# A change to a kernel

A Trainium2 kernel in raw Bass. Each change is traced through the code before it is run; then its result is given, and at the end why.

## The inputs

The reference program's inputs, by name, type and shape:

~~~text
x: float32 [8, 512, 1024]
ctx_2048: float32 [8, 512, 1024]
g_xattn: float32 [1]
g_ffn: float32 [1]
L0_xattn_Wi: float32 [3072, 16]
L0_xattn_bi: float32 [16]
L0_xattn_Wf: float32 [3072, 16]
L0_xattn_bf: float32 [16]
L0_xattn_ln_scale: float32 [1024]
L0_ffn_router_w: float32 [16, 1024]
L0_ffn_gate_w: float32 [16, 1024, 512]
L0_ffn_up_w: float32 [16, 1024, 512]
L0_ffn_down_w: float32 [16, 512, 1024]
L0_ffn_shared_gate_w: float32 [1024, 1024]
L0_ffn_shared_up_w: float32 [1024, 1024]
L0_ffn_shared_down_w: float32 [1024, 1024]
~~~

## The kernel

This version passes the check below. Parts that the changes do not touch are left out, as marked.

~~~python
from contextlib import ExitStack
import numpy as np
import concourse.bass as bass
from concourse import mybir
from concourse.alu_op_type import AluOpType as ALU
P = 128
B, S, D = 8, 512, 1024
T = B * S
NH, DH = 16, 64
NE, FE, FS = 16, 512, 1024
KD = D // P
NCH = T // P
CPB = S // P
HV = DH + 1
HG = 4
NG = NH // HG
LN_EPS, H_EPS = 1e-5, 1e-6
MIN_TILES = 2
# ... lines 19 to 21 left out
PIECES = 12
GUP = 8
# ... lines 24 to 30 left out
def ge_apart(eng, past, *waits):
    for sem, n in waits:
        ge(eng, sem, n)
    eng.sem_inc(past, 1)
class Chain:
    def __init__(self, eng, sem):
        self.eng, self.sem, self.base, self.n = eng, sem, 0, 0
# ... lines 38 to 44 left out
    def link(self, ins):
        self.step(ins)
        self.settle()
def mix_block(nc, t, keep):
    f32, f32r, i32, u32 = mybir.dt.float32, mybir.dt.float32r, mybir.dt.int32, mybir.dt.uint32
    ACT, AX = mybir.ActivationFunctionType, mybir.AxisListType
    with ExitStack() as ctx:
        def sb(name, shape, dt=f32):
            return ctx.enter_context(nc.sbuf_tensor(name, shape, dt))
        def pb(name, shape, dt=f32):
            return ctx.enter_context(nc.psum_tensor(name, shape, dt))
        def sem(name):
            return ctx.enter_context(nc.semaphore(name))
        ident = keep["ident"]
        upper = sb("upper", [P, P])
        ones = sb("ones", [P, P])
        headsel = sb("headsel", [NH, P])
        headmask = sb("headmask", [NH, KD])
        w_gate = sb("w_gate", [P, 2 * KD, 2 * NH])
        gate_bias = sb("gate_bias", [P, 1])
        fold = sb("fold", [P, 2 * NH])
        rw = sb("rw", [P, KD, 2, NE], f32r)
        lns = sb("lns", [P, D])
        gx = sb("gx", [P, 2])
# ... lines 69 to 89 stand in the diff
        st1, mv1, rs1 = sb("st1", [P, 2, 6]), sb("mv1", [P, 2]), sb("rs1", [P, 2])
        st2, mv2, rs2 = sb("st2", [P, 2, 6]), sb("mv2", [P, 2]), sb("rs2", [P, 2])
        gparts = sb("gparts", [P, P])
# ... lines 93 to 104 left out
        hot_acc = keep["hot_acc"]
# ... lines 106 to 119 left out
        p_logit = p_small[:, 456:456 + 2 * NE]
        p_rank = p_small[:, 488:488 + NE]
        past = sem("past")
        scale_in = sem("scale_in")
        const_in, table_in, scat0, scat1 = sem("const_in"), sem("table_in"), sem("scat0"), sem("scat1")
        x_in = sem("x_in")
        ct_in = [sem(f"ct_in{n}") for n in range(2)]
        cv_in = [sem(f"cv_in{n}") for n in range(2)]
# ... lines 128 to 134 stand in the diff
        w_hi_rdy, w_split = sem("w_hi_rdy"), sem("w_split")
        pool_set, dve_set, act_set = sem("pool_set"), sem("dve_set"), sem("act_set")
        dve_steps, scaled_rdy = sem("dve_steps"), sem("scaled_rdy")
        var1, rs1_rdy, q_rdy = sem("var1"), sem("rs1_rdy"), sem("q_rdy")
        q_ps, q_sb, qs_sb = sem("q_ps"), sem("q_sb"), sem("qs_sb")
        xn_ps, xh_sb, xl_sb = sem("xn_ps"), sem("xh_sb"), sem("xl_sb")
        h_ps, hh_sb, hl_sb = sem("h_ps"), sem("hh_sb"), sem("hl_sb")
        gu_ps, tanh_rdy, silu_rdy, h_rdy = sem("gu_ps"), sem("tanh_rdy"), sem("silu_rdy"), sem("h_rdy")
        y_ps, z_rdy = sem("y_ps"), sem("z_rdy")
        gates_ps, gparts_rdy, absf_rdy, lnf_rdy = sem("gates_ps"), sem("gparts_rdy"), sem("absf_rdy"), sem("lnf_rdy")
        gt_ps, neg_g_rdy, rows_rdy, cols_ps, cols_rdy = (sem("gt_ps"), sem("neg_g_rdy"), sem("rows_rdy"),
# ... lines 146 to 149 left out
        sc_ps, c_rdy, u_ps, u_rdy, ds_ps, state_rdy = (
            sem("sc_ps"), sem("c_rdy"), sem("u_ps"), sem("u_rdy"), sem("ds_ps"), sem("state_rdy"))
        cen_rdy, sq_rdy, var_rdy, hrs_rdy, o_rdy, x1_rdy = (
            sem("cen_rdy"), sem("sq_rdy"), sem("var_rdy"), sem("hrs_rdy"), sem("o_rdy"), sem("x1_rdy"))
        var2, rs2_rdy, xn_rdy = sem("var2"), sem("rs2_rdy"), sem("xn_rdy")
        lg_ps, hot_rdy, rank_ps, pos_rdy = sem("lg_ps"), sem("hot_rdy"), sem("rank_ps"), sem("pos_rdy")
# ... lines 156 to 159 left out
        xn_rows = t["xn"].rearrange("(c p) d -> c p d", p=P)
        y_spare = t["y"].rearrange("(c p) d -> c p d", p=P)[MAX_TILES - SPARE:MAX_TILES]
        s_rows = t["s_row"].rearrange("(o k) s -> o k s", o=2)
        q_flat = q[:, :, :].rearrange("p h d -> p (h d)")
        sq_flat = sq[:, :, :].rearrange("p h d -> p (h d)")
        state_flat = state[:, :, :].rearrange("p k d -> p (k d)")
# ... lines 166 to 177 stand in the diff
        def schedule(eng, chain, stages, fori):
            def turn(b, j):
                for stage, part in TURN:
                    at = j + OFFSET[stage]
                    where = (b + at // CPB, at % CPB) if at // CPB else (b, at)
                    if isinstance(where[0], int) and not 0 <= where[0] < B:
                        continue
                    if stage in stages:
                        stages[stage](int(part), *where)
            for stage, part, j in AHEAD:
                if stage in stages:
                    stages[stage](part, 0, j)
            for j in range(CPB):
                turn(0, j)
            before = chain.n if chain else 0
            with fori(1, B - 1) as b:
                if chain:
                    chain.base = (b - 1) * chain.per
                for j in range(CPB):
                    turn(b, j)
                if chain:
                    assert chain.n - before == chain.per, (chain.n - before, chain.per)
            if chain:
                chain.base = (B - 3) * chain.per
            for j in range(CPB + 3):
                turn(B - 1, j)
# ... lines 204 to 223 left out
        def tr_before(stage, part, b, j):
# ... lines 225 to 228 left out
            while True:
# ... lines 230 to 232 left out
                stage, part = tr_turn[n]
                cj = at + OFFSET[stage]
                where = (b + cj // CPB, cj % CPB) if cj // CPB else (b, cj)
                if isinstance(b, int):
                    if b * CPB + at < 0:
                        return tr_done(*tr_ahead[-1][0:2], 0, tr_ahead[-1][2])
                    if not 0 <= where[0] < B:
                        continue
                return tr_done(stage, part, *where)
        def tr_done(stage, part, b, j):
            c = b * CPB + j
            if stage == "Q":
                return q_sb, 2 * c + part - 1
# ... lines 246 to 251 stand in the diff
        @block.sync
        def _(sp):
            def stage_x(part, b, j):
                c = b * CPB + j
                ge(sp, q_rdy, c)
                sp.dma_start(x[:, :], x_rows[c]).then_inc(x_in, 16)
# ... lines 258 to 260 left out
            def stage_t(part, b, j):
                c = b * CPB + j
                ge(sp, sc_ps, NG * (c - 1))
                sp.dma_start(ctx_t[:, j % 2], t["ctx_t"][c]).then_inc(ct_in[j % 2], 16)
            def stage_r(part, b, j):
                c = b * CPB + j
                ge(sp, z_out[j % 2], 16 * (2 * b + j // 2))
                if isinstance(c, int) and c < 2:
                    sp.wait_ge(w_split, PIECES - 1 + c)
                sp.dma_start(x1[:, j % 2, :], x_rows[c]).then_inc(x1_in[j % 2], 16)
# ... lines 271 to 280 left out
            def stage_w(part, b, j):
# ... lines 282 to 288 left out
            def stage_a(part, b, j):
# ... lines 290 to 310 left out
            def stage_f(part, b, j):
                c = b * CPB + j
                if part == 1 and j > 0:
# ... lines 314 to 316 left out
                    for o in range(2):
                        sp.dma_start(qs_t[DH * o:DH * o + DH, :, :].rearrange("p k s -> p (k s)"),
                                     s_rows[o].rearrange("k s -> (k s)").partition_broadcast(DH)).then_inc(sf_in, 16)
            def stage_e(part, b, j):
                c = b * CPB + j
                if part == 2:
                    ge(sp, xn_rdy, c + 1)
                    sp.dma_start(xn_rows[c], xn[:, :]).then_inc(xn_out, 16)
            def stage_j(part, b, j):
# ... lines 326 to 331 stand in the diff
            sp.dma_start(wv_raw, gate_rows[:, 2 * KD:3 * KD, :]).then_inc(const_in, 16)
            sp.wait_ge(dve_set, 5)
            sp.dma_start(gate_bias[0:2 * NH, :], t["gate_bias"].rearrange("(n o) -> n o", o=1)).then_inc(const_in, 16)
            sp.dma_start(rw_raw, t["rw"].rearrange("(k p) n -> p k n", p=P)).then_inc(const_in, 16)
            def load_scales():
# ... lines 337 to 340 left out
                sp.dma_start(t["lists"].rearrange("(p n) o -> p (n o)", p=P),
                             sq_flat[:, 0:(NE * CAP + P) // P].bitcast(i32)).then_inc(table_in, 16)
                for n in range(SPARE - NCH):
                    sp.dma_start(y_spare[NCH + n], x_rows[n]).then_inc(fill_in, 16)
            def stage_p(part, b, j):
# ... lines 346 to 354 stand in the diff
        def _(pool):
            nc.gpsimd.memset(sq_flat[:, 0:(NE * CAP + P) // P], 0.0).then_inc(pool_set, 1)
# ... lines 357 to 365 left out
            nc.gpsimd.affine_select(out=headmask[:, :], in_=headmask[:, :], compare_op=ALU.is_ge, fill=0.0,
                                    base=0, pattern=[[-2, KD]], channel_multiplier=1).then_inc(pool_set, 1)
            pool.wait_ge(pool_set, 8)
            nc.gpsimd.affine_select(out=headmask[:, :], in_=headmask[:, :], compare_op=ALU.is_ge, fill=0.0,
                                    base=1, pattern=[[2, KD]], channel_multiplier=-1).then_inc(pool_set, 1)
            nc.gpsimd.iota(tok_all[:, :], pattern=[[P, NCH]], base=0, channel_multiplier=1).then_inc(pool_set, 1)
            nc.gpsimd.iota(iota_e[:, :], pattern=[[1, NE]], base=0, channel_multiplier=0,
                           allow_small_or_imprecise_dtypes=True).then_inc(pool_set, 1)
            def stage_l(part, b, j):
# ... lines 375 to 377 left out
            def stage_a(part, b, j):
# ... lines 379 to 393 left out
            def stage_c(part, b, j):
# ... lines 395 to 398 left out
            def stage_d(part, b, j):
                c = b * CPB + j
                if part == 1:
# ... lines 402 to 404 left out
                    nc.gpsimd.tensor_tensor(sq_flat, sq_flat, lns[:, :], ALU.mult).then_inc(scaled_rdy, 1)
            def stage_e(part, b, j):
# ... lines 407 to 410 left out
                if part == 4:
                    if isinstance(c, int) and c == 0:
                        pool.wait_ge(table_in, 16)
                    ge(pool, pos_rdy, c + 1)
                    for k, done in ((0, scat0), (1, scat1)):
                        ge_apart(pool, past, (done, 16 * c))
                        nc.gpsimd.indirect_dma_start(
# ... lines 418 to 425 stand in the diff
            nc.scalar.activation(rw[:, :, 0, :], rw_raw, ACT.Copy).then_inc(act_set, 1)
            def stage_p(part, b, j):
                if turn_is_first(b, j):
# ... lines 429 to 431 left out
                    nc.scalar.activation(lns[:, :], lns[:, :], ACT.Copy, scale=gx[:, 0:1]).then_inc(act_set, 1)
                    nc.scalar.activation(keep["tgf"][:, :], gx[:, 1:2], ACT.Copy).then_inc(act_set, 1)
            def stage_w(part, b, j):
                if part > 0 and isinstance(b, int) and b == 0 and j < 2:
                    p = 6 * j + part - 1
                    act.wait_ge(wp_in[wp_slot(p)], wp_count(p))
                    nc.scalar.activation(w_hi[:, p, :], w_slot[wp_slot(p)], ACT.Copy).then_inc(w_hi_rdy, 1)
            def stage_q(part, b, j):
# ... lines 440 to 446 left out
            def stage_f(part, b, j):
# ... lines 448 to 451 left out
            def stage_n(part, b, j):
# ... lines 453 to 458 left out
            def stage_a(part, b, j):
# ... lines 460 to 481 left out
            def stage_b(part, b, j):
# ... lines 483 to 492 left out
            def stage_c(part, b, j):
                c = b * CPB + j
                if part == 1:
# ... lines 496 to 498 left out
                    nc.scalar.activation(sq[:, :, :], uc[:, j % 2, :, 0:DH], ACT.Square).then_inc(sq_rdy, 1)
            def stage_e(part, b, j):
# ... lines 501 to 504 left out
            def stage_u(part, b, j):
                c = b * CPB + j
                act.wait_ge(gu_ps, c + 1)
                ge(act, h_ps, c)
                nc.scalar.activation(th[:, :], p_g[:, :], ACT.Tanh, scale=0.5).then_inc(tanh_rdy, 1)
            def stage_h(part, b, j):
                c = b * CPB + j
# ... lines 512 to 518 stand in the diff
            chain = Chain(dve, dve_steps)
            chain.per = DVE_PER_BATCH
            step, settle, link = chain.step, chain.settle, chain.link
            nc.vector.memset(ones[:, :], 1.0).then_inc(dve_set, 1)
            nc.vector.memset(hot_acc[:, :], 0.0).then_inc(dve_set, 1)
            for n in range(2):
                nc.vector.memset(ctx_v[:, n, :, DH:HV], 1.0).then_inc(dve_set, 1)
# ... lines 526 to 528 left out
            nc.vector.tensor_reduce(out=headsel[:, 0:1], in_=idv[:, 0, :], axis=AX.X, op=ALU.add).then_inc(dve_set, 1)
            nc.vector.tensor_reduce(out=headsel[:, DH:DH + 1], in_=idv[:, 1, :], axis=AX.X, op=ALU.add).then_inc(dve_set, 1)
            nc.vector.tensor_reduce(out=fold[:, :], in_=ident[:, :].rearrange("p (g n) -> p n g", n=2 * NH), axis=AX.X, op=ALU.add).then_inc(dve_set, 1)
# ... lines 532 to 536 left out
            nc.vector.tensor_tensor(w_gate[:, KD:2 * KD, :], w_gate[:, KD:2 * KD, :], wv_raw, ALU.add).then_inc(dve_set, 1)
# ... lines 538 to 540 left out
            def stage_w(part, b, j):
# ... lines 542 to 546 left out
            def stage_l(part, b, j):
# ... lines 548 to 554 left out
            def stage_q(part, b, j):
# ... lines 556 to 561 left out
            def stage_a(part, b, j):
# ... lines 563 to 602 left out
            def stage_f(part, b, j):
# ... lines 604 to 609 left out
            def stage_s(part, b, j):
# ... lines 611 to 613 left out
            def stage_b(part, b, j):
# ... lines 615 to 624 left out
                if part == 4 and j < CPB - 1:
# ... lines 626 to 631 left out
                    for m in range(2):
                        half = state[:, 4 * m:4 * m + 4, :].rearrange("p j d -> p (j d)")
                        dve.wait_ge(ds_ps, 2 * n + m + 1)
                        if j > 0:
                            ins = nc.vector.tensor_tensor(half, half, p_u[m][:, 0:4 * HV], ALU.add)
                        else:
                            ins = nc.vector.tensor_copy(half, p_u[m][:, 0:4 * HV])
                        ins.then_inc(state_rdy, 1)
            def stage_c(part, b, j):
# ... lines 641 to 668 left out
            def stage_e(part, b, j):
# ... lines 670 to 720 left out
            def stage_n(part, b, j):
# ... lines 722 to 727 left out
            def stage_u(part, b, j):
                c = b * CPB + j
                dve.wait_ge(tanh_rdy, c + 1)
                nc.vector.scalar_tensor_tensor(out=th[:, :], in0=th[:, :], scalar=1.0, in1=p_g[:, :],
                                               op0=ALU.add, op1=ALU.mult).then_inc(silu_rdy, 1)
                dve.wait_ge(silu_rdy, c + 1)
                nc.vector.scalar_tensor_tensor(out=th[:, :], in0=th[:, :], scalar=0.5, in1=p_up[:, :],
                                               op0=ALU.mult, op1=ALU.mult).then_inc(h_rdy, 1)
# ... lines 736 to 740 left out
            def stage_j(part, b, j):
                c = b * CPB + j
                for n, p_y in enumerate((p_g, p_up)):
                    half = slice(512 * n, 512 * n + 512)
                    if isinstance(c, int) and c == 0:
                        dve.wait_ge(act_set, 4)
                    dve.wait_ge(y_ps, 2 * c + n + 1)
# ... lines 748 to 754 stand in the diff
            dve.wait_ge(rank_ps, NCH)
            dve.wait_ge(hot_rdy, NCH)
        @block.tensor
        def _(pe):
# ... lines 759 to 768 left out
            def stage_q(part, b, j):
# ... lines 770 to 774 left out
            def stage_n(part, b, j):
# ... lines 776 to 783 left out
            def stage_a(part, b, j):
# ... lines 785 to 813 left out
            def gate_up(part, b, j):
# ... lines 815 to 828 left out
            def stage_y(part, b, j):
                c = b * CPB + j
                n, first = (part - 1) // 2, (part - 1) % 2 == 0
# ... lines 832 to 869 left out
            def stage_b(part, b, j):
# ... lines 871 to 880 left out
                if part == 4:
                    if j < CPB - 1:
                        pe.wait_ge(ks_rdy, states_done(b, j) + 1)
                        for m in range(2):
# ... lines 885 to 890 left out
                            last.then_inc(ds_ps, 1)
            def stage_e(part, b, j):
                c = b * CPB + j
                if part == 3:
                    pe.wait_ge(xl_sb, 2 * c + 2)
                    pe.wait_ge(cols_rdy, 2 * capped(c + 4, NCH))
                    pe.wait_ge(dec_sb, decays_at_router(b, j))
                    for k in range(KD):
                        for a in range(2):
                            last = nc.tensor.matmul(p_logit, xt[:, a, k, :], rw[:, k, :, :].rearrange("p a e -> p (a e)"),
                                                    start=(k == 0 and a == 0), stop=(k == KD - 1 and a == 1))
                    last.then_inc(lg_ps, 1)
                if part == 4:
                    pe.wait_ge(hot_rdy, c + 1)
# ... lines 905 to 911 stand in the diff
        part = slice(shared_half * FE, (shared_half + 1) * FE)
        return t["sg"][:, part], t["su"][:, part], t["sd"][part, :]
    return tuple(t[n][bass.ds(e, 1)].rearrange("o a b -> (o a) b") for n in ("eg", "eu", "ed"))
def weights_in(eng, stage, matrices, which, done):
    places = (stage[:, 0:GUP, 0:FE], stage[:, 0:GUP, FE:D], stage[:, GUP:PIECES, :])
    for place, matrix, sem in zip(places[which], matrices[which], done):
        eng.dma_start(place, matrix.rearrange("(k p) f -> p k f", p=P)).then_inc(sem, 16)
def ffn_block(nc, t, keep):
    f32, f32r, i32 = mybir.dt.float32, mybir.dt.float32r, mybir.dt.int32
    ACT, AX = mybir.ActivationFunctionType, mybir.AxisListType
    with ExitStack() as ctx:
        tag = "b"
        def sb(name, shape, dt=f32):
            return ctx.enter_context(nc.sbuf_tensor(f"{name}_{tag}", shape, dt))
# ... lines 926 to 934 stand in the diff
        y = sb("y", [P, D])
        base_row = sb("base_row", [P, D])
        p_x = [ctx.enter_context(nc.psum_tensor(f"p_x{n}_{tag}", [P, 4, P], f32)) for n in range(2)]
        p_g = ctx.enter_context(nc.psum_tensor(f"p_g_{tag}", [P, FE], f32))
        p_up = ctx.enter_context(nc.psum_tensor(f"p_up_{tag}", [P, FE], f32))
# ... lines 940 to 960 stand in the diff
        y_ps, y_rdy, join_step, z_rdy = sem("y_ps"), sem("y_rdy"), sem("join_step"), sem("z_rdy")
        slot_now, slot_last = sb("slot_now", [P, 2], i32), sb("slot_last", [P, 2], i32)
# ... lines 963 to 972 stand in the diff
                body(i, i - 1, 0, None, False, "routed", False)
            with eng.Fori(1, NE) as e:
                begin = start(eng, e)
                body(begin, lambda: start(eng, e, 1), e, None, True, "routed", False)
                with eng.Fori(begin + 1, start(eng, e + 1)) as i:
# ... lines 978 to 985 left out
        def start(eng, e, less=0):
# ... lines 987 to 992 left out
        def _(sp):
            def load_weights(e):
                ge(sp, gu_split, GUP * e)
                weights_in(sp, stage, expert_weights(t, e, 1), slice(0, 2), (wg_in, wu_in))
                ge(sp, d_split, (PIECES - GUP) * e)
                weights_in(sp, stage, expert_weights(t, e, 1), slice(2, 3), (wd_in,))
            def store_routed(q):
                sp.wait_ge(y_rdy, 2 * q + 2)
                sp.dma_start(t["y"][bass.ds(q * P, P), :], y[:, :]).then_inc(y_out, 16)
            def load_base(c):
                ge(sp, z_rdy, c)
                sp.dma_start(base_row[:, :], base_rows[c]).then_inc(base_in, 16)
# ... lines 1005 to 1012 stand in the diff
                store_routed(i - 1)
            with sp.Fori(1, NE - 1) as e:
                store_routed(start(sp, e, 1))
                load_weights(e + 1)
                with sp.Fori(start(sp, e) + 1, start(sp, e + 1)) as i:
                    store_routed(i - 1)
            store_routed(start(sp, NE - 1, 1))
            load_weights(NE)
            with sp.Fori(start(sp, NE - 1) + 1, start(sp, NE)) as i:
                store_routed(i - 1)
            store_routed(start(sp, NE, 1))
            before = start(sp, NE)
# ... lines 1025 to 1030 stand in the diff
                load_x(c + 2)
                load_base(c)
                store_joined(c)
            for left in (4, 3, 2, 1):
                c = NCH - left
# ... lines 1036 to 1043 left out
            for n in range(2):
                half = slice(512 * n, 512 * n + 512)
                sp.wait_ge(last_z, n + 1)
                sp.dma_start(z_rows[NCH - 1][:, half], y[:, half]).then_inc(z_out, 16)
            sp.wait_ge(z_out, 16 * (NCH + 1))
        @block.gpsimd
        def _(pool):
            def rows_of(i, e, c, first):
                if c is None:
# ... lines 1053 to 1058 left out
                    pool.dma_start(idx[:, :], list_parts[bass.ds(part, 1)].rearrange("o p w -> (o p) w")
                                   ).then_inc(idx_in, 16)
                ge_apart(pool, past, (idx_in, 16 * i + 16 if c is None else 0), (xt_ps, i))
                if c is None:
                    nc.gpsimd.indirect_dma_start(
                        out=xg[:, :], out_offset=None, in_=t["xn"],
                        in_offset=bass.IndirectOffsetOnAxis(ap=idx[:, :], axis=0)).then_inc(x_in, 16)
                else:
                    pool.dma_start(xg[:, :], xn_rows[c]).then_inc(x_in, 16)
            first_tile = [0]
            list_parts = t["lists"].rearrange("(n p) w -> n p w", p=P)
# ... lines 1070 to 1075 stand in the diff
                    gather(c - 1, c)
            def gather(k, c):
                if isinstance(c, int) and c == 1:
                    own = start(pool, NE)
                    pool.wait_ge(y_out, 16 * own)
                    pool.wait_ge(slots_rdy, 1)
                ge_apart(pool, past, (z_rdy, k))
                fetch(k, c, slot_now, ((r0[:, :], r0_in), (r1[:, :], r1_in)))
            def fetch(k, c, slot, places):
                for m in range(2):
                    nc.gpsimd.tensor_copy(slot[:, m:m + 1], slot_i[:, bass.ds(2 * k + m, 1)]).then_inc(slot_step, 1)
                ge_apart(pool, past, (slot_step, 2 * c))
                for m, (r, done) in enumerate(places):
                    nc.gpsimd.indirect_dma_start(
                        out=r, out_offset=None, in_=t["y"],
                        in_offset=bass.IndirectOffsetOnAxis(ap=slot[:, m:m + 1], axis=0)).then_inc(done, 16)
# ... lines 1092 to 1096 left out
        def _(act):
            def split_gu(i, e):
                act.wait_ge(wg_in, 16 * e + 16)
                act.wait_ge(wu_in, 16 * e + 16)
                ge(act, gu_ps, i)
                for p in range(GUP):
                    nc.scalar.activation(w_hi[:, p, :], stage[:, p, :], ACT.Copy).then_inc(gu_hi, 1)
            def split_d(i, e, prev):
                act.wait_ge(wd_in, 16 * e + 16)
                if prev:
                    act.wait_ge(y_ps, 2 * i)
                for p in range(GUP, PIECES):
                    nc.scalar.activation(w_hi[:, p, :], stage[:, p, :], ACT.Copy).then_inc(d_hi, 1)
            def h_high(i):
                act.wait_ge(ht_ps, i)
                nc.scalar.activation(ht_hi[:, :, :], p_h[:, :, :], ACT.Copy).then_inc(ht_hi_rdy, 1)
            def x_high(i):
                act.wait_ge(xt_ps, i + 1)
                for n in range(2):
                    nc.scalar.activation(xt_hi[:, 4 * n:4 * n + 4, :], p_x[n][:, :, :], ACT.Copy).then_inc(xt_hi_rdy, 1)
            def y_left(q):
                ge(act, y_out, 16 * q)
                act.wait_ge(y_ps, 2 * q + 1)
                nc.scalar.activation(y[:, 0:512], p_y[0][:, :], ACT.Copy).then_inc(y_rdy, 1)
            def y_right(q):
# ... lines 1122 to 1128 stand in the diff
                if not (isinstance(i, int) and i < 2) and (c is None or isinstance(c, int) and c < 2):
                    y_right(q)
                if prev:
                    h_high(i)
                act.wait_ge(gu_ps, i + 1)
# ... lines 1134 to 1143 left out
        def _(dve):
            def split(p, sem_hi, n_hi, sem_lo):
                dve.wait_ge(sem_hi, n_hi)
                nc.vector.tensor_tensor(w_lo[:, p, :], stage[:, p, :], w_hi[:, p, :].bitcast(f32), ALU.subtract
                                        ).then_inc(sem_lo, 1)
            def split_gu(i, e):
# ... lines 1150 to 1156 stand in the diff
                    split(p, d_hi, (PIECES - GUP) * e + (p - GUP + 1), d_split)
            def h_low(i):
                dve.wait_ge(ht_hi_rdy, i)
                nc.vector.tensor_tensor(ht_lo[:, :, :], p_h[:, :, :], ht_hi[:, :, :].bitcast(f32), ALU.subtract
                                        ).then_inc(ht_rdy, 1)
            def x_low(i):
                for n in range(2):
                    dve.wait_ge(xt_hi_rdy, 2 * i + (n + 1))
                    nc.vector.tensor_tensor(xt_lo[:, 4 * n:4 * n + 4, :], p_x[n][:, :, :],
                                            xt_hi[:, 4 * n:4 * n + 4, :].bitcast(f32), ALU.subtract).then_inc(xt_rdy, 1)
            def silu_up(i):
                dve.wait_ge(tanh_rdy, i + 1)
                nc.vector.scalar_tensor_tensor(out=sg[:, :], in0=th[:, :], scalar=1.0, in1=p_g[:, :],
                                               op0=ALU.add, op1=ALU.mult).then_inc(silu_step, 1)
                dve.wait_ge(silu_step, i + 1)
                nc.vector.scalar_tensor_tensor(out=h[:, :], in0=sg[:, :], scalar=0.5, in1=p_up[:, :],
                                               op0=ALU.mult, op1=ALU.mult).then_inc(h_rdy, 1)
            def join(q, c):
                k = c - 1
                final = isinstance(c, int) and c == NCH
                near, far = last_r if final else (r0[:, :], r1[:, :])
                base = last_base if final else base_row[:, :]
                dve.wait_ge(*((last_base_in, 16) if final else (base_in, 16 * c)))
                dve.wait_ge(*((last_in[0], 16) if final else (r0_in, 16 * c)))
                nc.vector.tensor_scalar(near, near, keep["wts"][:, bass.ds(2 * k, 1)], None, ALU.mult
                                        ).then_inc(join_step, 1)
                dve.wait_ge(*((last_in[1], 16) if final else (r1_in, 16 * c)))
                dve.wait_ge(join_step, 4 * k + 1)
                nc.vector.scalar_tensor_tensor(out=near, in0=far, scalar=keep["wts"][:, bass.ds(2 * k + 1, 1)],
                                               in1=near, op0=ALU.mult, op1=ALU.add).then_inc(join_step, 1)
                dve.wait_ge(join_step, 4 * k + 2)
                if isinstance(c, int) and c == 1:
                    dve.wait_ge(y_out, 16 * q)
                ge(dve, z_out, 16 * k)
                for n in range(2):
                    half = slice(512 * n, 512 * n + 512)
                    dve.wait_ge(y_ps, 2 * q + (n + 1))
                    nc.vector.tensor_tensor(near[:, half], p_y[n][:, :], near[:, half], ALU.add).then_inc(join_step, 1)
# ... lines 1195 to 1199 left out
                if not final:
                    last.then_inc(z_rdy, 1)
            def tables():
                steps = [0]
                def link(ins):
# ... lines 1205 to 1228 stand in the diff
                if first:
                    split_gu(i, e)
                if prev:
                    h_low(i)
                silu_up(i)
                if not last:
                    x_low(i + 1)
                if prev == "shared":
# ... lines 1237 to 1246 stand in the diff
        def _(pe):
            trio = ((xt_hi, w_hi), (xt_lo, w_hi), (xt_hi, w_lo))
            def turn_x(i, c):
                if c is None or isinstance(c, int) and c == 0:
                    pe.wait_ge(x_in, 16 * i + 16)
# ... lines 1252 to 1272 left out
            def body(i, q, e, c, first, prev, last):
                ge(pe, h_rdy, i)
                for k in range(KD):
                    if k % 4 == 0:
                        pe.wait_ge(xt_rdy, 2 * i + (k // 4 + 1))
                    pe.wait_ge(gu_split, GUP * e + (k + 1))
# ... lines 1279 to 1284 left out
                mm.then_inc(gu_ps, 1)
                if not last:
                    turn_x(i + 1, c)
                if prev:
                    down(i, e - 1 if first else e)
# ... lines 1290 to 1297 stand in the diff
    f32 = mybir.dt.float32
    with ExitStack() as ctx:
        shapes = {"ident": [P, P], "iota_e": [P, NE], "hot_acc": [P, NE], "tgf": [P, 1],
# ... lines 1301 to 1306 stand in the diff
    import numpy as _np
    import concourse.bacc as _bacc
    from concourse import mybir as _mybir
    from concourse.bass_utils import run_bass_kernel_spmd as _run
    a = {k: _np.asarray(v) for k, v in inputs.items()}
    ctx = a["ctx_2048"].reshape(T, D)
# ... lines 1313 to 1330 left out
    f32, i32 = _mybir.dt.float32, _mybir.dt.int32
# ... lines 1332 to 1344 left out
~~~

## The check

Each version is built for the chip and then run in the instruction-level simulator with its race detector on. The run must end, and the outputs must be finite and agree with the reference within bounds. A version can fail by a data race, a semaphore race, a deadlock, NaN or inf, wrong values, a read of memory that it has not written, or a refusal by the build. The simulator fills memory that was never written with NaN and refuses most reads of bytes that still belong to an earlier tile.

## Change 1, to the kernel above

~~~diff
--- before.py
+++ after.py
@@ -69,21 +69,22 @@
         iota_e = keep["iota_e"]
         tok_all = sb("tok_all", [P, NCH], i32)
         mhalf = sb("mhalf", [P, NH])
-        w_hi, w_lo = sb("w_hi", [P, PIECES, D], f32r), sb("w_lo", [P, PIECES, D], f32r)
-        x = sb("x", [P, D])
-        ctx_t = sb("ctx_t", [P, 2, KD, P])
+        w_hi, w_lo = keep["w_hi"], keep["w_lo"]
+        stage = keep["stage"]
+        ctx_t = stage[:, 0:2, :].rearrange("p n (k s) -> p n k s", k=KD)
+        q_t = stage[:, 2:4, :].rearrange("p n (k s) -> p n k s", k=KD)
+        gbd = stage[:, 4:6, :].rearrange("p n (h s) -> p (n h) s", s=P)
+        ks = stage[:, 6, :].rearrange("p (h d) -> p h d", h=NH)
+        qs_t = stage[:, 7, :].rearrange("p (k s) -> p k s", k=KD)
+        cmat = stage[:, 8, :].rearrange("p (n g s) -> p n g s", n=2, g=HG)
+        q = stage[:, 9, :].rearrange("p (h d) -> p h d", h=NH)
+        x = stage[:, 10, :]
+        sq = stage[:, 11, :].rearrange("p (h d) -> p h d", h=NH)
         ctx_v = sb("ctx_v", [P, 2, NH, HV])
-        q = sb("q", [P, NH, DH])
-        q_t = sb("q_t", [P, 2, KD, P])
-        qs_t = sb("qs_t", [P, KD, P])
-        gbd = sb("gbd", [P, NH, P])
-        ks = sb("ks", [P, NH, DH])
-        cmat = sb("cmat", [P, 2, HG, P])
         uc = sb("uc", [P, 2, NH, HV])
         state = sb("state", [P, KD, HV])
-        sq = sb("sq", [P, NH, DH])
         x1 = sb("x1", [P, 2, D])
-        xn = sb("xn", [P, D])
+        xn = keep["xn"]
         xt = sb("xt", [P, 2, KD, P], f32r)
         ht = sb("ht", [P, 2, FE // P, P], f32r)
         th = sb("th", [P, FE])
@@ -128,7 +129,11 @@
         g_out, s_out, sf_in, sx_rdy = sem("g_out"), sem("s_out"), sem("sf_in"), sem("sx_rdy")
         gb_in = [sem(f"gb_in{n}") for n in range(2)]
         x1_in = [sem(f"x1_in{n}") for n in range(2)]
-        z_out = [sem(f"z_out{n}") for n in range(2)]
+        z_out = keep["mid_out"]
+        w0_in = keep["w0_in"]
+        cnt_ps, cnt_step = sem("cnt_ps"), sem("cnt_step")
+        idx, idx_in, row0_in = keep["idx"], keep["idx0_in"], keep["row0_in"]
+        gu0_hi, gu0_split = keep["gu0_hi"], keep["gu0_split"]
         xn_out = sem("xn_out")
         fill_in = sem("fill_in")
         wp_in = [sem(f"wp_in{n}") for n in range(SLOTS)]
@@ -166,12 +171,13 @@
         wv_raw = state_flat[:, 0:2 * NH * KD].rearrange("p (k n) -> p k n", k=KD)
         rw_raw = state_flat[:, 2 * NH * KD:2 * NH * KD + NE * KD].rearrange("p (k n) -> p k n", k=KD)
         w_slot = (x1[:, 0, :], x1[:, 1, :], xn[:, :], uc[:, 1, :, :].rearrange("p h d -> p (h d)")[:, 0:D])
-        TURN = ("U1", "K7", "K8", "A2", "D1", "H1", "B0", "A3", "P1", "E1", "Y1", "A4", "E2", "A1", "B1", "Y2", "B2",
-                "Y3", "W1", "F1", "A5", "T1", "J1", "Y4", "N1", "B3", "A6", "L1", "W2", "A7", "N2", "G1", "W3", "W4",
-                "R1", "F2", "A9", "A8", "S1", "B4", "Q1", "E3", "G2", "Q2", "G3", "G4", "G5", "G6", "C1", "F3", "C2",
-                "W5", "X1", "E4", "Q3", "W6")
+        TURN = ("V1", "U1", "K7", "K8", "A2", "D1", "H1", "O1", "B0", "A3", "P1", "E1", "Y1", "A4", "E2", "A1", "B1",
+                "Y2", "B2", "Y3", "W1", "F1", "A5", "T1", "J1", "Y4", "N1", "B3", "A6", "L1", "W2", "A7", "N2", "G1",
+                "W3", "W4", "R1", "F2", "A9", "A8", "S1", "B4", "Q1", "E3", "G2", "Q2", "G3", "G4", "G5", "G6", "C1",
+                "F3", "C2", "W5", "X1", "E4", "Q3", "W6", "Z1")
         OFFSET = {"X": 3, "L": 2, "Q": 2, "T": 2, "A": 1, "S": 1, "F": 1, "B": 0, "W": 0, "C": -1, "R": -1,
-                  "D": -2, "E": -2, "N": -2, "G": -2, "P": 0, "K": -3, "U": -3, "H": -3, "Y": -3, "J": -3}
+                  "D": -2, "E": -2, "N": -2, "G": -2, "P": 0, "K": -3, "U": -3, "H": -3, "Y": -3, "J": -3,
+                  "V": -1, "Z": -2, "O": -3}
         AHEAD = (("T", 1, 0), ("L", 1, 0), ("Q", 1, 0), ("Q", 2, 0), ("Q", 3, 0), ("X", 1, 1), ("A", 1, 0),
                  ("T", 1, 1), ("W", 0, 0), ("A", 2, 0), ("A", 3, 0), ("A", 4, 0), ("A", 5, 0), ("A", 7, 0), ("L", 1, 1),
                  ("Q", 1, 1), ("Q", 2, 1), ("Q", 3, 1), ("X", 1, 2), ("A", 8, 0), ("A", 9, 0))
@@ -246,6 +252,8 @@
             if stage == "N":
                 return xl_sb, 2 * c + part
             return hl_sb, c + 1
+        def is_last(b, j):
+            return isinstance(b, int) and b * CPB + j == NCH - 1
         def turn_is_first(b, j):
             return isinstance(b, int) and b == 0 and j == 0
         block = ctx.enter_context(nc.Block())
@@ -326,6 +334,20 @@
                 c = b * CPB + j
                 ge(sp, z_rdy, c + 1)
                 sp.dma_start(z_rows[c], x1[:, j % 2, :]).then_inc(z_out[j % 2], 16)
+            def stage_v(part, b, j):
+                if is_last(b, j):
+                    sp.wait_ge(gates_ps, NCH)
+                    sp.wait_ge(sc_ps, NG * NCH)
+                    sp.wait_ge(c_rdy, NG * NCH)
+                    sp.wait_ge(qs_sb, (CPB - 1) * B)
+                    sp.wait_ge(u_ps, NG * NCH)
+                    sp.wait_ge(ds_ps, 2 * (CPB - 1) * B)
+                    weights_in(sp, stage, expert_weights(t, 0), slice(0, 2), w0_in[0:2])
+            def stage_z(part, b, j):
+                if is_last(b, j):
+                    sp.wait_ge(q_ps, 2 * NCH)
+                    sp.wait_ge(x1_rdy, NCH)
+                    weights_in(sp, stage, expert_weights(t, 0), slice(2, 3), w0_in[2:3])
             gate_rows = t["w_gate"].rearrange("(k p) n -> p k n", p=P)
             sp.dma_start(x[:, :], x_rows[0]).then_inc(x_in, 16)
             sp.dma_start(w_gate[:, :, :], gate_rows[:, 0:2 * KD, :]).then_inc(const_in, 16)
@@ -346,9 +368,7 @@
                 if turn_is_first(b, j):
                     load_scales()
             schedule(sp, None, {"P": stage_p, "X": stage_x, "T": stage_t, "R": stage_r, "W": stage_w, "A": stage_a, "D": stage_d,
-                                "F": stage_f, "E": stage_e, "J": stage_j}, sp.Fori)
-            for n in range(2):
-                sp.wait_ge(z_out[n], 16 * NCH // 2)
+                                "F": stage_f, "E": stage_e, "J": stage_j, "V": stage_v, "Z": stage_z}, sp.Fori)
             sp.wait_ge(xn_out, 16 * NCH)
             sp.wait_ge(fill_in, 16 * SPARE)
         @block.gpsimd
@@ -418,8 +438,12 @@
                             out=t["lists"], out_offset=bass.IndirectOffsetOnAxis(ap=posi[:, j % 2, k:k + 1], axis=0),
                             in_=tok[:, j % 2:j % 2 + 1], in_offset=None).then_inc(done, 16)
             schedule(pool, None, {"L": stage_l, "A": stage_a, "C": stage_c, "D": stage_d, "E": stage_e}, pool.Fori)
-            pool.wait_ge(scat0, 16 * NCH)
-            pool.wait_ge(scat1, 16 * NCH)
+            ge_apart(pool, past, (scat0, 16 * NCH), (scat1, 16 * NCH))
+            pool.dma_start(idx[:, :], t["lists"][0:P, :]).then_inc(idx_in, 16)
+            ge_apart(pool, past, (idx_in, 16), (xn_out, 16 * NCH), (xn_ps, 2 * NCH))
+            nc.gpsimd.indirect_dma_start(
+                out=xn[:, :], out_offset=None, in_=t["xn"],
+                in_offset=bass.IndirectOffsetOnAxis(ap=idx[:, :], axis=0)).then_inc(row0_in, 16)
         @block.scalar
         def _(act):
             act.wait_ge(const_in, 64)
@@ -512,7 +536,14 @@
                 act.wait_ge(h_ps, c + 1)
                 ge(act, y_ps, 2 * c)
                 nc.scalar.activation(ht[:, 0, :, :], p_tr[:, :, :], ACT.Copy).then_inc(hh_sb, 1)
-            schedule(act, None, {"P": stage_p, "W": stage_w, "Q": stage_q, "F": stage_f, "N": stage_n, "A": stage_a, "B": stage_b, "C": stage_c, "E": stage_e,
+            def stage_o(part, b, j):
+                if is_last(b, j):
+                    act.wait_ge(gu_ps, NCH)
+                    for n in range(2):
+                        act.wait_ge(w0_in[n], 16)
+                    for p in range(GUP):
+                        nc.scalar.activation(w_hi[:, p, :], stage[:, p, :], ACT.Copy).then_inc(gu0_hi, 1)
+            schedule(act, None, {"O": stage_o, "P": stage_p, "W": stage_w, "Q": stage_q, "F": stage_f, "N": stage_n, "A": stage_a, "B": stage_b, "C": stage_c, "E": stage_e,
                                  "U": stage_u, "H": stage_h}, act.Fori)
         @block.vector
         def _(dve):
@@ -748,7 +779,35 @@
                     last = nc.vector.scalar_tensor_tensor(out=x1[:, j % 2, half], in0=p_y[:, :], scalar=tgf[:, 0:1],
                                                           in1=x1[:, j % 2, half], op0=ALU.mult, op1=ALU.add)
                 last.then_inc(z_rdy, 1)
-            schedule(dve, chain, {"W": stage_w, "L": stage_l, "Q": stage_q, "A": stage_a, "S": stage_s, "B": stage_b,
+            def stage_o(part, b, j):
+                if is_last(b, j):
+                    dve.wait_ge(gu_ps, NCH)
+                    for p in range(GUP // 2):
+                        dve.wait_ge(gu0_hi, p + 1)
+                        nc.vector.tensor_tensor(w_lo[:, p, :], stage[:, p, :], w_hi[:, p, :].bitcast(f32), ALU.subtract
+                                                ).then_inc(gu0_split, 1)
+            def stage_z(part, b, j):
+                if not is_last(b, j):
+                    return
+                one_e, cnt_f, starts = gparts[:, 0:NE], gparts[:, NE:2 * NE], gparts[:, 2 * NE:3 * NE + 1]
+                cnt_i, starts_i = gparts[:, 4 * NE:5 * NE].bitcast(i32), keep["starts_i"]
+                steps = [0]
+                def count(ins):
+                    ins.then_inc(cnt_step, 1)
+                    steps[0] += 1
+                    dve.wait_ge(cnt_step, steps[0])
+                dve.wait_ge(gt_ps, NCH)
+                count(nc.vector.memset(one_e, 1.0))
+                count(nc.vector.memset(starts[:, 0:1], 0.0))
+                dve.wait_ge(cnt_ps, 1)
+                count(nc.vector.tensor_scalar(cnt_i, p_logit[:, 0:NE], float(P - 1), None, ALU.add))
+                count(nc.vector.tensor_scalar(cnt_i, cnt_i, 7, None, ALU.arith_shift_right))
+                count(nc.vector.tensor_scalar(cnt_f, cnt_i, float(MIN_TILES), None, ALU.max))
+                count(nc.vector.tensor_scalar(cnt_f[:, 0:1], cnt_f[:, 0:1], float(MIN_TILES + 1), None, ALU.max))
+                count(nc.vector.tensor_tensor_scan(starts[:, 1:NE + 1], one_e, cnt_f, 0.0, ALU.mult, ALU.add))
+                count(nc.vector.tensor_copy(starts_i[:, 0, :], starts))
+                count(nc.vector.tensor_scalar(starts_i[:, 1, :], starts, -1.0, None, ALU.add))
+            schedule(dve, chain, {"O": stage_o, "Z": stage_z, "W": stage_w, "L": stage_l, "Q": stage_q, "A": stage_a, "S": stage_s, "B": stage_b,
                                   "F": stage_f, "C": stage_c, "D": stage_d, "E": stage_e, "N": stage_n, "U": stage_u, "H": stage_h,
                                   "J": stage_j}, dve.Fori)
             settle()
@@ -905,7 +964,11 @@
                     nc.tensor.matmul(p_rank, upper[:, :], hot[:, 2, :], start=True, stop=False)
                     nc.tensor.matmul(p_rank, ones[:, :], hot_acc[:, :], start=False, stop=True
                                      ).then_inc(rank_ps, 1)
-            schedule(pe, None, {"Q": stage_q, "N": stage_n, "A": stage_a, "B": stage_b, "E": stage_e, "G": gate_up, "K": gate_up,
+            def stage_z(part, b, j):
+                if is_last(b, j):
+                    pe.wait_ge(pos_rdy, NCH)
+                    nc.tensor.matmul(p_logit[:, 0:NE], ones[:, :], hot_acc[:, :], start=True, stop=True).then_inc(cnt_ps, 1)
+            schedule(pe, None, {"Z": stage_z, "Q": stage_q, "N": stage_n, "A": stage_a, "B": stage_b, "E": stage_e, "G": gate_up, "K": gate_up,
                                 "H": stage_h, "Y": stage_y}, pe.Fori)
 def expert_weights(t, e, shared_half=0):
     if isinstance(e, int) and e == NE:
@@ -926,9 +989,7 @@
         def sem(name):
             return ctx.enter_context(nc.semaphore(f"{name}_{tag}"))
         ident, tgf = keep["ident"], keep["tgf"]
-        stage = sb("stage", [P, PIECES, D])
-        w_hi, w_lo = sb("w_hi", [P, PIECES, D], f32r), sb("w_lo", [P, PIECES, D], f32r)
-        xg = sb("xg", [P, D])
+        stage, w_hi, w_lo, xg = keep["stage"], keep["w_hi"], keep["w_lo"], keep["xn"]
         xt_hi, xt_lo = sb("xt_hi", [P, KD, P], f32r), sb("xt_lo", [P, KD, P], f32r)
         th, sg, h = sb("th", [P, FE]), sb("sg", [P, FE]), sb("h", [P, FE])
         ht_hi, ht_lo = sb("ht_hi", [P, FE // P, P], f32r), sb("ht_lo", [P, FE // P, P], f32r)
@@ -940,21 +1001,16 @@
         p_h = ctx.enter_context(nc.psum_tensor(f"p_h_{tag}", [P, FE // P, P], f32))
         p_y = [ctx.enter_context(nc.psum_tensor(f"p_y{n}_{tag}", [P, 512], f32)) for n in range(2)]
         r0, r1 = sb("r0", [P, D]), sb("r1", [P, D])
-        idx = sb("idx", [P, 1], i32)
-        cnt_i = sb("cnt_i", [P, NE], i32)
-        cnt_f = sb("cnt_f", [P, 2, NE])
-        one_e = sb("one_e", [P, NE])
-        starts = sb("starts", [P, NE + 1])
-        starts_i = sb("starts_i", [P, 2, NE + 1], i32)
+        idx, starts_i = keep["idx"], keep["starts_i"]
+        first_row = sb("first_row", [P, NE])
         hot = sb("hot", [P, 2 * NCH, NE])
         slot_f, slot_i = sb("slot_f", [P, 2 * NCH]), sb("slot_i", [P, 2 * NCH], i32)
-        ones = sb("ones", [P, P])
         past = sem("past")
-        wg_in, wu_in, wd_in = sem("wg_in"), sem("wu_in"), sem("wd_in")
+        wg_in, wu_in, wd_in = keep["w0_in"]
         xs_in = sem("xs_in")
-        x_in, idx_in, base_in, y_out, z_out, r0_in, r1_in = (
-            sem("x_in"), sem("idx_in"), sem("base_in"), sem("y_out"), sem("z_out"), sem("r0_in"), sem("r1_in"))
-        gu_hi, gu_split, d_hi, d_split = sem("gu_hi"), sem("gu_split"), sem("d_hi"), sem("d_split")
+        x_in, idx_in, mid_out = keep["row0_in"], keep["idx0_in"], keep["mid_out"]
+        base_in, y_out, z_out, r0_in, r1_in = sem("base_in"), sem("y_out"), sem("z_out"), sem("r0_in"), sem("r1_in")
+        gu_hi, gu_split, d_hi, d_split = keep["gu0_hi"], keep["gu0_split"], sem("d_hi"), sem("d_split")
         xt_ps, xt_hi_rdy, xt_rdy = sem("xt_ps"), sem("xt_hi_rdy"), sem("xt_rdy")
         gu_ps, tanh_rdy, silu_step, h_rdy = sem("gu_ps"), sem("tanh_rdy"), sem("silu_step"), sem("h_rdy")
         ht_ps, ht_hi_rdy, ht_rdy = sem("ht_ps"), sem("ht_hi_rdy"), sem("ht_rdy")
@@ -963,10 +1019,8 @@
         last_r, last_base = (stage[:, 0, :], stage[:, 1, :]), stage[:, 2, :]
         last_in, last_base_in = (sem("last_r0_in"), sem("last_r1_in")), sem("last_base_in")
         last_z = sem("last_z")
-        tab_step, tab_rdy, slots_rdy, slot_step = sem("tab_step"), sem("tab_rdy"), sem("slots_rdy"), sem("slot_step")
-        cnt_go, cnt_ps = sem("cnt_go"), sem("cnt_ps")
+        tab_step, slots_rdy, slot_step = sem("tab_step"), sem("slots_rdy"), sem("slot_step")
         def tiles(eng, body, finish):
-            eng.wait_ge(tab_rdy, 1)
             body(0, None, 0, None, True, None, False)
             body(1, 0, 0, None, False, "routed", False)
             with eng.Fori(2, start(eng, 1)) as i:
@@ -1005,8 +1059,6 @@
             def store_joined(c):
                 sp.wait_ge(z_rdy, c)
                 sp.dma_start(z_rows[c - 1], y[:, :]).then_inc(z_out, 16)
-            load_weights(0)
-            sp.wait_ge(tab_rdy, 1)
             load_weights(1)
             store_routed(0)
             with sp.Fori(2, start(sp, 1)) as i:
@@ -1025,6 +1077,8 @@
             def load_x(c):
                 sp.wait_ge(xt_ps, before + c)
                 sp.dma_start(xg[:, :], xn_rows[c]).then_inc(xs_in, 16)
+            for n in range(2):
+                sp.wait_ge(mid_out[n], 16 * NCH // 2)
             load_base(0)
             load_x(2)
             with sp.Fori(1, NCH - 4) as c:
@@ -1070,6 +1124,8 @@
             def body(i, q, e, c, first, prev, last):
                 if first:
                     first_tile[0] = i
+                if isinstance(i, int) and i == 0:
+                    return
                 if c is None or isinstance(c, int) and c < 2:
                     rows_of(i, e, c, first)
                 if prev == "shared":
@@ -1122,7 +1178,7 @@
                 act.wait_ge(y_ps, 2 * q)
                 nc.scalar.activation(y[:, 512:D], p_y[1][:, :], ACT.Copy).then_inc(y_rdy, 1)
             def body(i, q, e, c, first, prev, last):
-                if first:
+                if first and not (isinstance(i, int) and i == 0):
                     split_gu(i, e)
                 if callable(q):
                     q = q()
@@ -1150,7 +1206,7 @@
                 dve.wait_ge(wg_in, 16 * e + 16)
                 dve.wait_ge(wu_in, 16 * e + 16)
                 ge(dve, gu_ps, i)
-                for p in range(GUP):
+                for p in range(GUP // 2 if isinstance(i, int) and i == 0 else 0, GUP):
                     split(p, gu_hi, GUP * e + (p + 1), gu_split)
             def split_d(e):
                 for p in range(GUP, PIECES):
@@ -1205,24 +1261,11 @@
                     ins.then_inc(tab_step, 1)
                     steps[0] += 1
                     dve.wait_ge(tab_step, steps[0])
-                link(nc.vector.memset(ones[:, :], 1.0))
-                link(nc.vector.memset(one_e[:, :], 1.0))
-                link(nc.vector.memset(starts[:, 0:1], 0.0))
-                nc.vector.memset(xg[:, 0:1], 0.0).then_inc(cnt_go, 1)
-                dve.wait_ge(cnt_ps, 1)
-                link(nc.vector.tensor_scalar(cnt_i[:, :], p_y[0][:, 0:NE], float(P - 1), None, ALU.add))
-                link(nc.vector.tensor_scalar(cnt_i[:, :], cnt_i[:, :], 7, None, ALU.arith_shift_right))
-                link(nc.vector.tensor_scalar(cnt_f[:, 0, :], cnt_i[:, :], float(MIN_TILES), None, ALU.max))
-                link(nc.vector.tensor_scalar(cnt_f[:, 0, 0:1], cnt_f[:, 0, 0:1], float(MIN_TILES + 1), None, ALU.max))
-                link(nc.vector.tensor_tensor_scan(starts[:, 1:NE + 1], one_e[:, :], cnt_f[:, 0, :], 0.0, ALU.mult, ALU.add))
-                link(nc.vector.tensor_copy(starts_i[:, 0, :], starts[:, :]))
-                link(nc.vector.tensor_scalar(starts_i[:, 1, :], starts[:, :], -1.0, None, ALU.add))
-                nc.vector.memset(xg[:, 0:1], 0.0).then_inc(tab_rdy, 1)
-                link(nc.vector.tensor_scalar(cnt_f[:, 1, :], starts[:, 0:NE], float(P), None, ALU.mult))
+                link(nc.vector.tensor_scalar(first_row[:, :], starts_i[:, 0, 0:NE], float(P), None, ALU.mult))
                 link(nc.vector.tensor_tensor(hot[:, :, :], keep["iota_e"][:, None, :].to_broadcast([P, 2 * NCH, NE]),
                                              keep["eidx"][:, :, None].to_broadcast([P, 2 * NCH, NE]), ALU.is_equal))
                 link(nc.vector.tensor_tensor(hot[:, :, :], hot[:, :, :],
-                                             cnt_f[:, 1, None, :].to_broadcast([P, 2 * NCH, NE]), ALU.mult))
+                                             first_row[:, None, :].to_broadcast([P, 2 * NCH, NE]), ALU.mult))
                 link(nc.vector.tensor_reduce(out=slot_f[:, :], in_=hot[:, :, :], axis=AX.X, op=ALU.add))
                 nc.vector.tensor_tensor(slot_i[:, :], slot_f[:, :], keep["rank"][:, :], ALU.add).then_inc(slots_rdy, 1)
             def body(i, q, e, c, first, prev, last):
@@ -1237,10 +1280,11 @@
                     join(q, c)
                 if first:
                     split_d(e)
+                if isinstance(i, int) and i == 1:
+                    tables()
             def finish(i, q, e, c):
                 h_low(i)
                 join(q, c)
-            tables()
             x_low(0)
             tiles(dve, body, finish)
         @block.tensor
@@ -1290,8 +1334,6 @@
             def finish(i, q, e, c):
                 turn_h(i)
                 down(i, e)
-            pe.wait_ge(cnt_go, 1)
-            nc.tensor.matmul(p_y[0][:, 0:NE], ones[:, :], keep["hot_acc"][:, :], start=True, stop=True).then_inc(cnt_ps, 1)
             turn_x(0, None)
             tiles(pe, body, finish)
 def build(nc, t):
@@ -1301,6 +1343,14 @@
                   "eidx": [P, 2 * NCH], "rank": [P, 2 * NCH], "wts": [P, 2 * NCH]}
         t["s_row"] = nc.dram_tensor("mid_s_row", (NH, P), f32, kind="Internal").ap()
         keep = {n: ctx.enter_context(nc.sbuf_tensor(n, s, f32)) for n, s in shapes.items()}
+        f32r, i32 = mybir.dt.float32r, mybir.dt.int32
+        for n, s, dt in (("stage", [P, PIECES, D], f32), ("w_hi", [P, PIECES, D], f32r), ("w_lo", [P, PIECES, D], f32r),
+                         ("xn", [P, D], f32), ("idx", [P, 1], i32), ("starts_i", [P, 2, NE + 1], i32)):
+            keep[n] = ctx.enter_context(nc.sbuf_tensor(n, s, dt))
+        for n in ("idx0_in", "row0_in", "gu0_hi", "gu0_split"):
+            keep[n] = ctx.enter_context(nc.semaphore(n))
+        keep["w0_in"] = [ctx.enter_context(nc.semaphore(n)) for n in ("wg_in", "wu_in", "wd_in")]
+        keep["mid_out"] = [ctx.enter_context(nc.semaphore(f"mid_out{n}")) for n in range(2)]
         mix_block(nc, t, keep)
         ffn_block(nc, t, keep)
 def kernel(**inputs):
~~~

### Trace

1. Hunks in order.
- Buffers: `w_hi`, `w_lo`, `stage`, `xn` move to `keep`; nine mix buffers become views of `stage` rows 0 to 11; `x1`, `uc`, `state` and `ctx_v` stay local to the mix block.
- Semaphores: `z_out` becomes `keep["mid_out"]`; `w0_in`, `idx0_in`, `row0_in`, `gu0_hi`, `gu0_split` are shared by both blocks.
- TURN gains V1, O1, Z1, with offsets -1, -3, -2.
- SP gains `stage_v` and `stage_z`, which load expert 0; its closing `z_out` waits go.
- Pool fetches tile 0 rows at the end of mix; ACT and DVE split expert 0 in `stage_o`; PE and DVE compute counts in `stage_z` through `p_logit`, `gparts`, `starts_i`.
- ffn: `tab_rdy`, the old counts and `load_weights(0)` go; `mid_out` is waited before `load_base(0)`; `tables()` moves to the end of body 1.

2. Views. `stage` row n is 1024 floats. `ctx_t` takes rows 0-1 (2×8×128 = 2048), `q_t` 2-3, `gbd` 4-5 (16×128 = 2048), `ks` 6 (16×64), `qs_t` 7, `cmat` 8 (2×4×128), `q` 9, `x` 10, `sq` 11. None overlap and every rearrange divides.

3. Does `stage_v` overwrite a live row 0 to 7? It runs in tail turn at = 32 for c = 31, the first stage of that turn. It waits `gates_ps` 32, `sc_ps` 128, `c_rdy` 128, `qs_sb` 24, `u_ps` 128, `ds_ps` 48. Three state updates per batch, two halves, eight batches give 48. The names cover the readers of `ctx_t`/`q_t` (`sc_ps`), `ks` (`ds_ps`) and `qs_t` (`qs_sb`, `u_ps`); A and B of chunk 31 lie in turns 30 and 31, so no wait needs a later SP action. Most reading lines are left out; the printed waits show no gap.

4. Does `stage_z` overwrite rows 8 to 11 too soon? `cmat` falls under `u_ps`, already awaited by SP; `q` under `q_ps` 64; `x` is read to make `q`; `sq` falls under `x1_rdy` 32. The line `sp.wait_ge(x1_rdy, NCH)` closes the last of these.

5. Split counts. ACT raises `gu0_hi` to 8 in mix, after `gu_ps` 32 and both `w0_in` at 16; DVE raises `gu0_split` to 4 for p = 0..3, each after `gu0_hi` p+1. In ffn ACT skips i = 0 and DVE takes p = 4..7, so `gu_split` ends at 8. `load_weights(1)` asks for `GUP * 1 = 8` and `d_split` 4, which are reached. Expert 0 leaves each weight semaphore at 16, what `16 * e + 16` asks for at e = 0. The w_hi rows 0 to 7 are gate/up pieces, freed by `gu_ps` 32.

6. Row fetch. Pool waits both scatters at 512, reads `lists[0:P]`, waits `idx_in` 16, `xn_out` 512, `xn_ps` 64, then gathers to `xn`. Body 0 on Pool returns, leaving `x_in` at 16 as `turn_x(0)` wants. Body 1 waits `idx_in` 32, which the second index load meets. `idx` and `xn` are in `keep`, so the gather at block end holds no freed memory.

7. Counts. PE writes `p_logit[:, 0:NE]` after `pos_rdy` 32, DVE reads after `cnt_ps`. DVE waits `gt_ps` 32 before using `gparts`; 2·16 to 49 and 64 to 80 fit in 128 columns. Each step waits on `cnt_step`, so same-engine reads are safe; the Trainium skill says that the DRAIN does not make them so. Whether the last `hot_acc` update precedes `pos_rdy` is in left-out lines. `starts_i` is complete before DVE leaves mix, so dropping `tab_rdy` rests on the block boundary joining the engines.

8. Removed waits. The old SP ending was `sp.wait_ge(z_out[n], 16 * NCH // 2)`. What did it protect? `sp.dma_start(z_rows[c], x1[:, j % 2, :]).then_inc(z_out[j % 2], 16)` reads `x1`, which is still a local mix tensor. The stores for chunks 30 (`x1[:,0]`) and 31 (`x1[:,1]`) have no other completion wait in mix: `stage_r` for c = 31 waits only for `z_out[1]` at 16·15. The boundary can join the engines, but an SP DMA already issued finishes on its own, and the Trainium skill's DMA page names the completion semaphore as the ordering an author has. So mix may end with `x1` still being read.

9. Do ffn tensors take those bytes? Counting from the end of `keep`, with tensors laid out in order: upper, ones, headsel 1536; headmask 32; w_gate 2048; gate_bias 4; fold 128; rw 1024; lns 4096; gx 8; tok_all 128; mhalf 64: 9068. `ctx_v` to 17388, `uc` to 25708, `state` (8·65·4 = 2080) to 27788. `x1` is 27788 to 35980, its second half from 31884.
In ffn: xt_hi, xt_lo 8192; th, sg, h to 14336; ht_hi, ht_lo to 18432; y to 22528; base_row to 26624; r0 to 30720; r1 to 34816; first_row to 34880; hot (32·2·16·4 = 4096) to 38976. Thus `hot` shares about 1100 bytes with `x1[:,1]`, `r1` lies across both halves, and `r0` lies over the first half. Small padding in mix only moves `x1` up, into `hot`.

10. Does something order those writes after `mid_out`? Only SP waits on it, just before `load_base(0)`, after the last routed expert. DVE writes `hot` at the end of body 1, with waits on `tab_step` and on PE, ACT and Pool progress, none of them downstream of that SP wait. `store_routed(0)` is issued on SP earlier, and issue order on SP is not completion order.
The gather into r0/r1 at c = 1 waits `y_out` 16·own and `slots_rdy`. `base_row` ends at 26624, below `x1`. The new SP wait protects the DRAM rows that `load_base` reads, not the SBUF source of the stores.

11. In time the store is probably finished by body 1, so values should be right; the defect is the missing order. `tables()` in body 1 raises `slots_rdy` long before `gather` needs it, so no hang. Removed `cnt_go` and its PE wait go together.

12. Weighing. The weight preload, counts and row fetch close on printed lines. The fault found is the z store of chunk 31 reading `x1[:,1]` against DVE's write of `hot`, unordered once the mix-end waits moved. It rests on sequential stack placement and on the block end not waiting for SP's DMAs. A data race is the forecast; a pass would need one of those two to be otherwise.

Verdict before the run: it fails with a data race (chance of passing: 36 in 100).

### Result

The version failed with a data race.

~~~text
RaceCondition: Single-core race (core 0)
WRITE(first_row_b) without proper synchronization with prior op READ(x1) that updates mid_out1 to 256, but this WRITE only waited on mid_out1 >= 240. The prior op is SDMA packets on HWDGE queue of SP (qSPDynamicHW) engines 0,1,2,3,4,5,6,7,8,9,10,11,12,13,14,15 (#448 on engine 0).
Prior Instruction I-631 :  SP DMACopy wait:S[z_rdy]>=32 out=[dt.float32@mid_z_set+4063232:[[1024, 128], [1, 1024]]] in=[dt.float32@x1_set+1024:[[2048, 128], [1, 1024]]] queue=qSPDynamicHW mode=Copy oob_is_err=True cce_op=AluOpType.bypass single_packet=False ant_dge_precooked=True  update:S[mid_out1]+=16
Current Instruction I-8315 : DVE TensorScalarPtr out=[dt.float32@first_row_b_set:[[16, 128], [1, 16]]] in=[dt.int32@starts_i_set:[[34, 128], [1, 16]], 128] op0=AluOpType.mult reverse0=False op1=AluOpType.bypass reverse1=False apply_transpose=False is_tensor_scalar_addr=False is_scalar_tensor_tensor=False is_tensor_tensor_scan=False negate_second_output=False  update:S[tab_step_b]++1
~~~

## Trying a fix

Steps 8 to 10 found this: I-631 stores chunk 31 from `x1[:, 1]` and brings `mid_out1` to 256, while DVE waited only for 240. I-8315 writes `first_row`, which step 9 places at 34816 to 34880, inside that half. The mix block must again await both stores.

~~~diff
--- before.py
+++ after.py
@@ -370,4 +370,6 @@
             schedule(sp, None, {"P": stage_p, "X": stage_x, "T": stage_t, "R": stage_r, "W": stage_w, "A": stage_a, "D": stage_d,
                                 "F": stage_f, "E": stage_e, "J": stage_j, "V": stage_v, "Z": stage_z}, sp.Fori)
+            for n in range(2):
+                sp.wait_ge(z_out[n], 16 * NCH // 2)
             sp.wait_ge(xn_out, 16 * NCH)
             sp.wait_ge(fill_in, 16 * SPARE)
~~~

SP leaves the mix block only at 256 on both semaphores, so the block boundary orders every store from `x1` before `first_row`, `hot`, `r0` and `r1`. Each semaphore gets 16 stores of 16, so the count is reached. The early weights, counts and row fetch stay, and their DMAs write only kept tensors. The later waits become redundant. The remaining risk is a second fault further on in ffn that this message hid. Chance of passing: 85 in 100.

The patched version passed the check.

The run confirms the cause; it was not run on a chip. The patch cures the race and takes back the removed pair of waits. It orders more than needed: all of ffn now follows the last two stores, an overlap given up, though the early tiles write none of those bytes. "The mix block must again await both stores" is too strong: DVE could await both counts before `tables()`. The `mid_out` waits before `load_base(0)` could then go.

## Why change 1 failed

SBUF freed at a block's end may be written by an engine only after each SP DMA that still reads or writes it is known complete, as by its full completion count; the block boundary joins engines, not SP's DMAs. Before the change, SP's pair of `z_out` waits after its `schedule` call in mix protected these bytes.

On a chip nothing orders the write after the store's read. The Trainium skill's DMA page gives the completion semaphore as the order. So z rows of chunk 31 could take wrong values, though the store has probably finished by then.

The trace in hindsight. The forecast was right, and Steps 8 to 10 reached the true cause.

Step 12 is incomplete: it names "DVE's write of `hot`", while the write met first, which the message names, is `first_row_b`. Step 9 listed that tensor's span but named only `hot`, `r1` and `r0` as overlapping, and `tables()` writes `first_row` before `hot`.

The result settles the doubt in Step 12 about placement and about the block end not waiting for SP's DMAs. The write of `hot` was a further exposure, which the failing run stopped before. The patched version covers it too, since mix now ends after both stores.

Steps 3, 4 and 7 leaned partly on left-out lines.

To carry over. When a change moves or drops the wait that ends a block, list every DMA whose source or destination is a tensor freed there. Check that each write of a later tensor placed on those bytes, including the small tensor written first, is ordered after that DMA, as by its full completion count. A later DMA's write that stands behind the earlier read in the same ring is ordered without that count.
